# A change to a kernel

A Trainium2 kernel in raw Bass. Each change is traced through the code before it is run; then its result is given, and at the end why.

## The inputs

The reference program's inputs, by name, type and shape:

~~~text
x: float32 [16, 256, 128]
ctx_768: float32 [16, 64, 96]
mask_1x1xSxS2_bk0: bool [1, 1, 256, 64]
g_xattn: float32 [4]
g_ffn: float32 [4]
L0_xattn_Wq: float32 [128, 512]
L0_xattn_Wk: float32 [96, 512]
L0_xattn_Wv: float32 [96, 512]
L0_xattn_Wo: float32 [512, 128]
L0_xattn_bo: float32 [128]
L0_ffn_gate_w: float32 [8, 128]
L0_ffn_down_w: float32 [8, 64, 128]
L0_ffn_down_b: float32 [8, 64]
L0_ffn_up_w: float32 [8, 128, 64]
L0_ffn_up_b: float32 [8, 128]
L1_xattn_wq: float32 [128, 128]
L1_xattn_bq: float32 [128]
L1_xattn_wk: float32 [96, 128]
L1_xattn_bk: float32 [128]
L1_xattn_wv: float32 [96, 128]
L1_xattn_bv: float32 [128]
L1_xattn_wo: float32 [128, 128]
L1_xattn_bo: float32 [128]
L1_ffn_router_w: float32 [128, 8]
L1_ffn_router_b: float32 [8]
L1_ffn_we_gate: float32 [8, 128, 128]
L1_ffn_we_up: float32 [8, 128, 128]
L1_ffn_we_down: float32 [8, 128, 128]
L2_xattn_Wq: float32 [128, 1024]
L2_xattn_Wk: float32 [96, 1024]
L2_xattn_Wv: float32 [96, 1024]
L2_xattn_Wo: float32 [1024, 128]
L2_xattn_bo: float32 [128]
L2_ffn_gate_w: float32 [8, 128]
L2_ffn_gate_bias: float32 [8]
L2_ffn_w1: float32 [8, 128, 128]
L2_ffn_w3: float32 [8, 128, 128]
L2_ffn_w2: float32 [8, 128, 128]
L2_ffn_sw1: float32 [256, 128]
L2_ffn_sw3: float32 [256, 128]
L2_ffn_sw2: float32 [128, 256]
L3_xattn_ln_gamma: float32 [128]
L3_xattn_ln_beta: float32 [128]
L3_xattn_Wq: float32 [128, 1024]
L3_xattn_Wkv: float32 [96, 2048]
L3_xattn_Wo: float32 [1024, 128]
L3_xattn_bo: float32 [128]
L3_ffn_clip_x: float32 [1]
L3_ffn_clip_down: float32 [1]
L3_ffn_w_gate: float32 [352, 128]
L3_ffn_w_up: float32 [352, 128]
L3_ffn_w_down: float32 [128, 352]
~~~

## The kernel

This version passes the check below. Parts that the changes do not touch are left out, as marked.

~~~python
from contextlib import ExitStack
import concourse.bass as bass
from concourse import mybir
F32 = mybir.dt.float32
# ... lines 5 to 10 stand in the diff
ds = bass.ds
P = 128
BATCHES = 16
SEQ = 256
D = 128
KEYS = 64
DC = 96
TILES = BATCHES * SEQ // P
BANK = 512
# ... lines 20 to 26 stand in the diff
BIG = 3e38
class Layer:
    def __init__(self, l, H, dh, K, before):
        self.l, self.H, self.dh, self.K, self.scale = l, H, dh, K, dh ** -0.5
# ... lines 31 to 41 left out
ATTN = []
# ... lines 43 to 48 left out
class Signals:
    def __init__(self, sem):
        self.x_loaded = sem("x_loaded")
        self.small_loaded = sem("small_loaded")
# ... lines 53 to 56 left out
        self.f0_loaded = sem("f0_loaded")
# ... lines 58 to 79 left out
        self.bq_made = sem("bq_made")
# ... lines 81 to 98 left out
        self.out_done = sem("out_done")
# ... lines 100 to 106 left out
        self.xT2_evac = sem("xT2_evac")
        self.ctx_b_done = sem("ctx_b_done")
        self.g_done = sem("g_done")
# ... lines 110 to 139 stand in the diff
        self.w2_evac = sem("w2_evac")
        self.gu_done = sem("gu_done")
# ... lines 142 to 170 left out
def opening(step):
    for t in OPENING:
        step(t, t % 4, t // 4)
def beside(step, t, between):
    step(t, t % 4, t // 4, between)
# ... lines 176 to 189 left out
def done(eng, sem, n):
    if not isinstance(n, int) or n >= 0:
        eng.wait_ge(sem, n + 1)
# ... lines 193 to 198 left out
def flamingo_program(nc, io):
    with ExitStack() as ctx:
        def sb(name, shape, dt=F32):
            return ctx.enter_context(nc.sbuf_tensor(name, shape, dt))
        def ps(name, shape, dt=F32):
            return ctx.enter_context(nc.psum_tensor(name, shape, dt))
        def sem(name):
            return ctx.enter_context(nc.semaphore(name))
        S = [ps("S0", [P, 1024]), ps("S1", [P, 1024])]
        PT = ps("PT", [P, 1024])
        GV = ps("GV", [P, BANK])
        OX = ps("OX", [P, BANK])
# ... lines 211 to 216 left out
        xnT = sb("xnT", [P, TILES * P])
        ctxT = sb("ctxT", [P, BATCHES * KEYS])
        arena = sb("arena", [P, 12288])
        probs = arena[:, 0:4096].rearrange("p (n c) -> p n c", n=4)
        G = arena[:, 4096:8192].rearrange("p (n c) -> p n c", n=4)
# ... lines 222 to 232 left out
        ident = sb("ident", [P, P])
        ident_bf = sb("ident_bf", [P, P], BF16)
        ones = sb("ones", [P, P])
# ... lines 236 to 238 left out
        tg = sb("tg", [P, 8])
# ... lines 240 to 262 left out
        xn2 = sb("xn2", [P, 2, D])
        nmax = sb("nmax", [P, 2, 16])
# ... lines 265 to 286 stand in the diff
        rb = sb("rb", [P, TILES, 8])
        oh1 = sb("oh1", [P, TILES, 8])
        oh2 = sb("oh2", [P, TILES, 8])
        m1 = sb("m1", [P, TILES])
        m2 = sb("m2", [P, TILES])
        r1 = sb("r1", [P, TILES])
        r2 = sb("r2", [P, TILES])
        xn2T = ra[:, :, :].rearrange("p t e -> p (t e)").rearrange("p (n t) -> p n t", n=2)
        gate = sb("gate", [P, TILES, 10])
        moe1 = sb("moe1", [P, 3, 8, P])
# ... lines 297 to 304 stand in the diff
        w_high = sb("w_high", [P, 2 * 10 * P], F32R)
        w_low = sb("w_low", [P, 2 * 10 * P], F32R)
        hid = arena[:, 1024:2048].rearrange("p (a t) -> p a t", a=2)
# ... lines 308 to 337 left out
        def _(sp):
            def load(dst, src, sm):
                sp.dma_start(dst, src).then_inc(sm, 16)
            def attention_weights(a):
# ... lines 342 to 352 left out
                else:
                    sp.dma_start(wk_in[0:DC, 0:w], io[f"L{l}_xattn_{nm[1]}"]).then_inc(s.attn_w_loaded, 16)
                    sp.dma_start(wv_in[0:DC, 0:w], io[f"L{l}_xattn_{nm[2]}"]).then_inc(s.attn_w_loaded, 16)
                sp.dma_start(wo_in[:, 0:w].rearrange("p (c n) -> p c n", n=D),
                             io[f"L{l}_xattn_{nm[3]}"].rearrange("(c p) n -> p c n", p=P)).then_inc(s.attn_w_loaded, 16)
# ... lines 358 to 369 left out
            for l in range(1, 4):
                load(bo_in[:, l, :], io[f"L{l}_xattn_bo"].partition_broadcast(P), s.small_loaded)
            load(ln_g[:, :], io["L3_xattn_ln_gamma"].rearrange("(p a) -> p a", a=1), s.small_loaded)
            load(ln_b[:, :], io["L3_xattn_ln_beta"].rearrange("(p a) -> p a", a=1), s.small_loaded)
# ... lines 374 to 387 stand in the diff
            for n, w in enumerate(("w1", "w3", "w2")):
                load(moe2_in[:, n, 0:8, :], io["L2_ffn_" + w].rearrange("e f d -> f e d"), s.f2_loaded)
            load(moe2_in[:, 0, 8:10, :], io["L2_ffn_sw1"].rearrange("(e f) d -> f e d", f=P), s.f2_loaded)
# ... lines 391 to 401 left out
            for n in range(2):
                sp.wait_ge(stored[n], 16 * (GROUPS // 2))
        W_LOADS = [64, 160, 224, 288]
        @block.gpsimd
        def _(pool):
# ... lines 407 to 417 left out
            pool.affine_select(out=ident[:, :], in_=ident[:, :], compare_op=ALU.not_equal, fill=1.0, base=0,
                               pattern=[[-1, P]], channel_multiplier=1).then_inc(s.consts2, 1)
            pool.affine_select(out=hmask[:, :], in_=hmask[:, :], compare_op=ALU.is_ge, fill=0.0, base=0,
                               pattern=[[-8, 16]], channel_multiplier=1).then_inc(s.consts2, 1)
# ... lines 422 to 425 left out
            def attention(a):
                steps_of_layer = sum(TILES * (1 if b.l != 3 else 6) for b in ATTN[:a.l])
                per = 6 if a.l == 3 else 1
                def step(t, r, i, between=None):
# ... lines 430 to 468 left out
                    if a.l == 1 and r % 2 == 0 and is_batch(b):
                        par = ((r + 4) // 2) % 2
                        done(pool, s.scores_done, a.tile0 + 2 * b - 3)
                        src = kT[:, ds(b * KEYS, KEYS)].unsqueeze(1).to_broadcast([P, 16, KEYS])
# ... lines 473 to 476 left out
            def split(high, low, src, sm, n):
                pool.tensor_copy(high, src).then_inc(sm, 1)
                pool.wait_ge(sm, n + 1)
# ... lines 480 to 486 stand in the diff
                for g in range(2):
                    split_tokens(l, g, slice(g, g + 1))
                with pool.Fori(2, GROUPS) as g:
                    pool.wait_ge(s.gu_done, E * g + (K0 - E))
                    split_tokens(l, g, ds(g % 2, 1))
            pool.wait_ge(s.consts2, 4)
            pool.wait_ge(s.ctxT_evac, 2)
# ... lines 494 to 518 stand in the diff
            opening(step)
            steps(pool, step)
# ... lines 521 to 541 left out
            for g in range(2, GROUPS):
                xg = xnT[:, g * BANK:(g + 1) * BANK]
                done(pool, s.x_scaled, g)
                pool.tensor_scalar(xg, xg, MAGIC + QMAX, MAGIC - QMAX - 1.0, ALU.min, ALU.max).then_inc(s.xq_clamped, 1)
            over_partitions(1)
            def add_y(g, r):
                done(pool, s.y_mul, g)
                pool.tensor_tensor(x[:, ds(4 * g, 4), :], y[:, r, :, :], x[:, ds(4 * g, 4), :], ALU.add).then_inc(s.y_done, 1)
# ... lines 550 to 555 left out
        def _(act):
            for q in range(2):
                act.wait_ge(s.ctxT_done, q + 1)
                act.activation(ctxT[0:DC, BANK * q:BANK * q + BANK], S[0][0:DC, BANK * q:BANK * q + BANK], ACT.Copy).then_inc(s.ctxT_evac, 1)
            def gates():
                act.wait_ge(s.gates_loaded, GATES)
# ... lines 562 to 568 stand in the diff
                    act.wait_ge(s.wt_done, n + 1)
                    act.activation(wT[:, c, 0:P + 2 * K], wT_bank(c)[:, 0:P + 2 * K], ACT.Copy).then_inc(s.wt_evac, 1)
                if between:
                    between()
                if a.small:
# ... lines 574 to 579 stand in the diff
                        if out is M and a.small:
                            continue
                        act.wait_ge(s.m_done if out is M else s.mn_done, (a.md0 if out is M else a.mn0) + q + 1)
                        by_parity = out[0:K, 8 * q:8 * q + 8, :].rearrange("p (c e) d -> p e c d", e=2)
                        for e in range(2):
                            ins = act.activation(by_parity[:, e, :, :], banks[e][0:K, :].rearrange("p (c d) -> p c d", d=D), func, scale=scale)
                        ins.then_inc(sm, 1)
            def attention(a):
                routed, rt0 = a.l in (1, 2), TILES * (a.l - 1)
                def step(t, r, i, between=None):
                    n = t + 1
                    if is_tile(n):
                        done(act, s.sub_done, a.tile0 + n)
                        pr = probs[:, (r + 1) % 4, 0:a.H * KEYS]
                        act.activation(pr, pr, ACT.Exp).then_inc(s.exp_done, 1)
                    n = t + 3
                    if is_tile(n):
# ... lines 597 to 600 left out
                        dst = xT[:, (r + 3) % 2, :]
# ... lines 602 to 606 left out
                    if is_tile(n):
                        done(act, s.xT2_done, a.tile0 + n)
                        dst = xn2T[:, (r + 1) % 2, :] if routed else xnT[:, ds(n * P, P)]
# ... lines 610 to 614 left out
                    def filled(k):
                        if r % 2 == 1:
# ... lines 617 to 621 left out
                            dst = G[:, ds(2 * (pair % 2), 2), 256 * kk:256 * kk + 256]
# ... lines 623 to 635 left out
                    if is_tile(n):
                        for k in range(a.halves):
                            done(act, s.turned, a.half0 + a.halves * n + k)
                            done(act, s.out_done, a.tile0 + n - 2)
                            act.activation(pT[:, r % 2, BANK * k:BANK * k + BANK], PT[:, BANK * k:BANK * k + BANK],
                                           ACT.Copy).then_inc(s.turned_evac, 1)
                    if a.small and is_tile(t + 3):
                        done(act, s.q1_done, t + 3)
                        done(act, s.scores_done, a.tile0 + t + 1)
                        act.activation(qT[:, (r + 3) % 2, :], GV[:, 0:P], ACT.Identity, scale=a.scale, bias=bq_scaled[:, :]).then_inc(s.q1_evac, 1)
# ... lines 646 to 648 left out
                    if routed and is_tile(t - 3):
                        act.wait_ge(s.xT2_evac, a.tile0 + t - 2)
                        act.activation(xnT[:, ds((t - 3) * P, P)], xn2T[:, (r + 1) % 2, :], ACT.Copy).then_inc(s.xnT_copied, 1)
                return step
            prep(ATTN[0], gates)
# ... lines 654 to 687 stand in the diff
                    done(act, s.gu_done, k)
                    done(act, s.hid_done, k - 2)
                    act.activation(silu[:, e % 2, :], S[0][:, BANK * (e % 2):BANK * (e % 2) + BANK], ACT.Silu).then_inc(s.silu_done, 1)
# ... lines 691 to 695 left out
                for e in range(0, E, 2):
                    k = K0 + E * (GROUPS - 1) + e
                    one(k, e)
                    if e in OPENING_EXPERT:
# ... lines 700 to 708 stand in the diff
                act.activation(r2[:, :], r1[:, :], ACT.Exp).then_inc(s.route_exp, 1)
            prep(ATTN[2], second_exp)
            step2 = attention(ATTN[2])
            moe(1, step2)
            steps(act, step2)
            for q in range(8):
                act.wait_ge(s.w2_done, q + 1)
                n = P * min(4, 30 - 4 * q)
                dst = w_high[:, BANK * q:BANK * q + n] if q < 5 else moe2_down[:, 4 * q - 20:min(4 * q - 16, 10), :].rearrange("p e n -> p (e n)")
                act.activation(dst, S[0][:, BANK * (q % 2):BANK * (q % 2) + n], ACT.Copy).then_inc(s.w2_evac, 1)
            act.wait_ge(s.route_step, ROUTE["exp2_ready"])
            act.activation(ra[:, :, :], lg[:, :, :], ACT.Exp).then_inc(s.route_exp, 1)
# ... lines 721 to 724 left out
            for q in range(3):
                act.wait_ge(s.q_done, q + 1)
                act.activation(wq3[:, q, :, :].rearrange("p c n -> p (c n)"), S[q % 2][:, 0:384], ACT.Copy).then_inc(s.q_evac, 1)
# ... lines 728 to 730 left out
            def gate3(g):
                act.activation(xnT[:, ds(g * BANK, BANK)], xnT[:, ds(g * BANK, BANK)], ACT.Identity,
                               scale=sx[:, 1:2], bias=magic[:, :]).then_inc(s.x_scaled, 1)
            def integers_x(g):
# ... lines 735 to 738 left out
                act.activation(xq[:, ds(g, 1), :].rearrange("p a t -> p (a t)"), xnT[:, ds(g * BANK, BANK)], ACT.Identity,
                               bias=neg_magic[:, :]).then_inc(s.xq_made, 1)
            def silu_of(g, c):
                done(act, s.gu3_done, 3 * g + c)
                done(act, s.h3_done, 3 * (g - 1) + c)
                src = S[0][:, BANK * c:BANK * c + BANK] if c < 2 else PT[:, 0:BANK]
# ... lines 745 to 777 left out
        def _(dve):
            dve.memset(ctxT[DC:P, :], 1.0).then_inc(s.ctx_ones, 1)
            def prep(a):
                if a.l:
                    dve.wait_ge(s.add_row_made, 2 * a.l)
                dve.tensor_scalar(add_row[:, :], bo_in[:, a.l, :], tg[:, a.l:a.l + 1], 1.0 / a.H, ALU.mult, ALU.mult).then_inc(s.add_row_made, 1)
                dve.wait_ge(s.add_row_made, 2 * a.l + 1)
                row = N[DC:DC + 1, 0:a.H, :]
                bias = add_row[DC:DC + 1, :].unsqueeze(1).to_broadcast([1, a.H, D])
                if a.small:
                    dve.wait_ge(s.n_evac, a.mn0 + a.H // 8)
                    dve.tensor_tensor(row, row, bias, ALU.add).then_inc(s.add_row_made, 1)
                else:
                    dve.tensor_copy(row, bias).then_inc(s.add_row_made, 1)
            def attention(a):
                H = a.H
# ... lines 794 to 861 left out
            def top2(n, p, L, A, B, one, two, v1, v2, t1):
                bc = lambda v: v.unsqueeze(2).to_broadcast([p, n, 8])
                rv = rev[0:p, :].unsqueeze(1).to_broadcast([p, n, 8])
                route(dve.tensor_reduce(v1, L, AX.X, ALU.max))
                route(dve.tensor_tensor(A, L, bc(v1), ALU.is_equal))
                route(dve.tensor_tensor(A, A, rv, ALU.mult))
                route(dve.tensor_reduce(t1, A, AX.X, ALU.max))
                route(dve.tensor_tensor(one, A, bc(t1), ALU.is_equal))
                route(dve.scalar_tensor_tensor(out=B, in0=one, scalar=-BIG, in1=L, op0=ALU.mult, op1=ALU.add))
                route(dve.tensor_reduce(v2, B, AX.X, ALU.max))
                route(dve.tensor_tensor(A, B, bc(v2), ALU.is_equal))
                route(dve.tensor_tensor(A, A, rv, ALU.mult))
                route(dve.tensor_reduce(t1, A, AX.X, ALU.max))
                route(dve.tensor_tensor(two, A, bc(t1), ALU.is_equal))
            def at(name):
                assert ROUTE[name] == route_count[0], (name, route_count[0])
# ... lines 878 to 883 left out
            dve.wait_ge(s.small_loaded, SMALL)
# ... lines 885 to 891 left out
            steps(dve, step)
# ... lines 893 to 944 stand in the diff
            q = link(dve, s.q_step, [0])
            q(dve.tensor_reduce(q_max[:, 0:6], q_in[:, 0:2, :, :].rearrange("p a c d -> p (a c) d"), AX.X, ALU.max, apply_absolute_value=True))
# ... lines 947 to 950 left out
            q(dve.reciprocal(q_inv[:, 0:7], q_max[:, 0:7]))
            q(dve.tensor_scalar(row_d[:, :], ident[:, :], q_max[:, 6:7], tg[:, 7:8], ALU.mult, ALU.mult))
# ... lines 953 to 967 stand in the diff
            def moe(l, step):
# ... lines 969 to 1084 left out
            def scale_h(g):
                hv = hid3[:, 0:2, g * BANK:(g + 1) * BANK]
                dve.tensor_scalar(hv, hv, sx[:, 3:4], MAGIC, ALU.mult, ALU.add).then_inc(s.h_scaled, 1)
            def clamp_h(g):
                hv = hq[:, g % 2, :, :]
# ... lines 1090 to 1106 left out
        def _(pe):
            def mm(out, lhsT, rhs, start=True, stop=True):
                return pe.matmul(out, lhsT, rhs, start=start, stop=stop)
# ... lines 1110 to 1116 left out
            for n in range(8):
                ins = pe.transpose(S[0][0:DC, P * n:P * n + P], ctx_in[:, n, :], ident[:, :])
# ... lines 1119 to 1125 stand in the diff
                    pe.wait_ge(s.ctxT_evac, 2)
                for c in range(a.wchunks):
                    if c >= 4:
                        pe.wait_ge(s.wt_evac, a.prep0 + c - 3)
                    if c == 2 and a.l == 3:
                        pe.wait_ge(s.w2_evac, 8)
                        pe.wait_ge(s.w2_low, 5)
                    o = wT_bank(c)
                    pe.transpose(o[:, 0:P], wq_in[:, c * P:c * P + P], ident[:, :])
                    pe.transpose(o[:, P:P + K], wk_in[0:K, c * P:c * P + P], ident[0:K, 0:K])
                    pe.transpose(o[:, P + K:P + 2 * K], wv_in[0:K, c * P:c * P + P], ident[0:K, 0:K]).then_inc(s.wt_done, 1)
                pe.wait_ge(s.wt_evac, a.prep0 + min(a.wchunks, 4))
# ... lines 1138 to 1143 stand in the diff
                             for h in range(8 * q, 8 * q + 8)]
                    if q == 1:
                        pe.wait_ge(s.wt_evac, a.prep0 + a.wchunks)
                    if not a.small:
                        for h, cols, rows in heads:
                            ins = mm(m_banks[q][h % 2][0:K, cols], wT[rows, h // 2, P:P + K], wT[rows, h // 2, 0:P])
                        ins.then_inc(s.m_done, 1)
                    for h, cols, rows in heads:
                        if a.small:
                            ins = mm(n_banks[q][h % 2][0:K, cols], kvm[:, h, :], wo_in[:, 0:P])
                        else:
                            c = h // 2
                            ins = mm(n_banks[q][h % 2][0:K, cols], wT[rows, c, P + K:P + 2 * K], wo_in[rows, c * P:c * P + P])
                    ins.then_inc(s.mn_done, 1)
                if a.l == 0:
                    keep_busy(WARM_MN, S[0])
                pe.wait_ge(s.m_evac, a.mn0 + a.H // 8)
                pe.wait_ge(s.n_evac, a.mn0 + a.H // 8)
            def attention(a):
                H, K = a.H, a.K
                routed, rt0 = a.l in (1, 2), TILES * (a.l - 1)
                def step(t, r, i, between=None):
                    n = t + 2
                    if is_tile(n):
                        T, p = a.tile0 + n, r % 2
# ... lines 1169 to 1277 left out
                    if a.small and is_tile(t + 3):
# ... lines 1279 to 1283 left out
                        mm(GV[:, 0:P], wq1, xT[:, (r + 3) % 2, :]).then_inc(s.q1_done, 1)
# ... lines 1285 to 1295 left out
            step = attention(ATTN[0])
            opening(step)
# ... lines 1298 to 1368 stand in the diff
                        done(pe, sm, k - 2)
                        cols = slice(P * (E * n + e), P * (E * n + e) + P)
# ... lines 1371 to 1437 left out
            def gate_up3(g):
                done(pe, s.xq_made, g)
                rhs = xq[:, ds(g, 1), :].rearrange("p a t -> p (a t)")
                for c in range(3):
# ... lines 1442 to 1444 left out
                    mm(S[1][:, BANK * c:BANK * c + BANK] if c < 2 else PT[:, BANK:2 * BANK], wq3[:, 1, c, :], rhs).then_inc(s.gu3_done, 1)
# ... lines 1446 to 1457 left out
            pe.wait_ge(s.h3_done, 3 * GROUPS)
            down3(0, 0)
            down3(1, 1)
            with pe.Fori(1, 4) as i:
# ... lines 1462 to 1479 stand in the diff
def kernel(**inputs):
    import numpy as np
    import concourse.bacc as bacc
# ... lines 1483 to 1490 stand in the diff
    flamingo_program(nc, io)
    got = run_bass_kernel_spmd(nc, [arrays], core_ids=[0])
    return got.results[0]["out"]
~~~

## The check

Each version is built for the chip and then run in the instruction-level simulator with its race detector on. The run must end, and the outputs must be finite and agree with the reference within bounds. A version can fail by a data race, a semaphore race, a deadlock, NaN or inf, wrong values, a read of memory that it has not written, or a refusal by the build. The simulator fills memory that was never written with NaN and refuses most reads of bytes that still belong to an earlier tile. The race detector takes semaphore waits and drains, with what follows from them, as order. Queue order serves between TensorE's matmuls and transposes, except in the row-tile case below; on another engine it does not order a compute instruction's write after an earlier compute instruction's read, whatever the distance. It also counts as data races, when nothing orders them, two engines on one PSUM bank and 32-partition quadrant, reads included; two matmuls from different row tiles of one tiling mode into one bank and quadrant; and two Pool instructions in which different Q7 cores both read or both write the same 16 partitions, the cores being counted from each operand's start partition. A wait on an engine's compute instruction covers its earlier compute instructions. Most reads of SBUF or PSUM bytes last written under another tensor's name are refused, padding included.

## Change 1, to the kernel above

~~~diff
--- before.py
+++ after.py
@@ -5,6 +5,7 @@
 BF16 = mybir.dt.bfloat16
 F32R = mybir.dt.float32r
 U8 = mybir.dt.uint8
+I32 = mybir.dt.int32
 ALU = mybir.AluOpType
 ACT = mybir.ActivationFunctionType
 AX = mybir.AxisListType
@@ -20,7 +21,8 @@
 GROUPS = TILES // 4
 EPS = 1e-5
 EXPERTS = 8
-UP0 = 2 * EXPERTS * P
+BN = 64
+OPENING_BATCH = {12: -5, 13: -4, 14: -3}
 MAGIC = 12582912.0
 QMAX = 127.0
 NEG = -1e30
@@ -110,30 +112,26 @@
         self.g_evac = sem("g_evac")
         self.v_done = sem("v_done")
         self.v_evac = sem("v_evac")
-        self.w0_done = sem("w0_done")
-        self.w0_evac = sem("w0_evac")
-        self.w0_low = sem("w0_low")
         self.f0_logits = sem("f0_logits")
-        self.f0_lg = sem("f0_lg")
         self.f0_exp = sem("f0_exp")
-        self.f0_router_T = sem("f0_router_T")
+        self.f0_picks_T = sem("f0_picks_T")
+        self.f0_gates_T = sem("f0_gates_T")
+        self.f0_idx = sem("f0_idx")
         self.f0_T_evac = sem("f0_T_evac")
         self.f0_cols = sem("f0_cols")
+        self.f0_cols_evac = sem("f0_cols_evac")
+        self.wd_made = sem("wd_made")
+        self.wu_made = sem("wu_made")
         self.up0_done = sem("up0_done")
         self.act0_done = sem("act0_done")
-        self.gated0_done = sem("gated0_done")
         self.down0_done = sem("down0_done")
         self.x0_done = sem("x0_done")
         self.router_done = sem("router_done")
         self.router_evac = sem("router_evac")
         self.xnT_copied = sem("xnT_copied")
-        self.sel_step = sem("sel_step")
         self.w2_low = sem("w2_low")
         self.route_exp = sem("route_exp")
         self.route_step = sem("route_step")
-        self.gwT_done = sem("gwT_done")
-        self.gwT_evac = sem("gwT_evac")
-        self.gates_made = sem("gates_made")
         self.x_split = sem("x_split")
         self.w_split = sem("w_split")
         self.w2_done = sem("w2_done")
@@ -265,22 +263,20 @@
         zsum = sb("zsum", [P, 2, 16])
         zinv = sb("zinv", [P, 2, 16])
         pT = sb("pT", [P, 2, 1024])
-        w0 = sb("w0", [P, 8, P])
-        h0 = arena[:, 0:4096].rearrange("p (a j t) -> p a j t", a=2, j=4)
-        db_in = sb("db_in", [4, P])
+        wd_all = sb("wd_all", [P, EXPERTS * BN])
+        wd_sel = arena[:, 2048:4096].rearrange("p (b c) -> p b c", b=BATCHES)
+        wu_sel = arena[:, 8192:10240].rearrange("p (b d) -> p b d", b=BATCHES)
+        h0 = arena[:, 7168:8192].rearrange("p (a t) -> p a t", a=4)
+        db_in = sb("db_in", [8, BN])
         upb_in = sb("upb_in", [8, D])
-        gw_in = sb("gw_in", [8, 2, D])
-        gw_db = sb("gw_db", [P, 20])
-        gwT = gw_db[:, 0:16].rearrange("p (a e) -> p a e", a=2)
-        db_col = gw_db[:, 16:20]
+        gwT = sb("gwT", [P, 2, 8])
         router_w = sb("router_w", [P, 8])
         router_b = sb("router_b", [P, 8])
         gbias = sb("gbias", [P, 8])
         pooled = sb("pooled", [P, BATCHES])
-        sel_e = pT[0:8, 0, 0:512].rearrange("p (j n) -> p j n", j=4)
-        w0T = sb("w0T", [8, BATCHES])
-        w0col = sb("w0col", [P, 4, BATCHES])
-        w0bias = arena[0:8, 8192:10240].rearrange("p (b d) -> p b d", b=BATCHES)
+        picks0 = sb("picks0", [1, 2, BATCHES], I32)
+        w0T = sb("w0T", [8, 3, BATCHES])
+        w0col = sb("w0col", [P, 2, BATCHES])
         rev = sb("rev", [P, 8])
         lg = sb("lg", [P, TILES, 8])
         ra = sb("ra", [P, TILES, 8])
@@ -297,8 +293,7 @@
         moe2_flat = sb("moe2_flat", [P, 5120])
         moe2_in = moe2_flat[:, 0:3840].rearrange("p (a e n) -> p a e n", a=3, e=10)
         moe2_down = moe2_flat[:, 3840:5120].rearrange("p (e n) -> p e n", e=10)
-        down_in = moe2_flat[:, 3840:4352].rearrange("p (j d) -> p j d", j=4)
-        up_in = moe2_flat[:, 4352:4864].rearrange("p (j n) -> p j n", j=4)
+        wu_all = moe2_flat[:, 3840:4864]
         silu = arena[:, 0:1024].rearrange("p (a t) -> p a t", a=2)
         xh = sb("xh", [P, 2, BANK], F32R)
         xl = sb("xl", [P, 2, BANK], F32R)
@@ -374,14 +369,14 @@
             load(bq_in[:, :], io["L1_xattn_bq"].rearrange("(p a) -> p a", a=1), s.small_loaded)
             load(router_b[:, :], io["L1_ffn_router_b"].partition_broadcast(P), s.small_loaded)
             load(gbias[:, :], io["L2_ffn_gate_bias"].partition_broadcast(P), s.small_loaded)
-            load(gw_in[:, 0, :], io["L0_ffn_gate_w"], s.small_loaded)
-            load(gw_in[:, 1, :], io["L2_ffn_gate_w"], s.small_loaded)
+            load(gwT[:, :, :].rearrange("p a e -> p (a e)"), io["gates_T"], s.small_loaded)
             load(mask_in[:, :, :], io["mask_1x1xSxS2_bk0"].rearrange("a b (h p) k -> p (a b h) k", p=P), s.small_loaded)
             sp.wait_ge(s.consts2, 4)
-            load(down_in[:, :, :], io["L0_ffn_down_w"].rearrange("(j e) c d -> (e c) j d", e=2), s.f0_loaded)
-            load(up_in[:, :, :].rearrange("p j (e c) -> p (j e) c", e=2), io["L0_ffn_up_w"].rearrange("e d c -> d e c"), s.f0_loaded)
+            load(wd_all[:, :], io["L0_down_T"], s.f0_loaded)
+            for n in range(2):
+                load(wu_all[BN * n:BN * n + BN, :], io["L0_up_T"], s.f0_loaded)
             load(upb_in[:, :], io["L0_ffn_up_b"], s.f0_loaded)
-            load(db_in[:, :], io["L0_ffn_down_b"].rearrange("(j e) c -> j (e c)", e=2), s.f0_loaded)
+            load(db_in[:, :], io["L0_ffn_down_b"], s.f0_loaded)
             for n, w in enumerate(("we_gate", "we_up", "we_down")):
                 load(moe1[:, n, :, :], io["L1_ffn_" + w].rearrange("e d f -> d e f"), s.f1_loaded)
             load(router_w[:, :], io["L1_ffn_router_w"], s.f1_loaded)
@@ -480,7 +475,7 @@
                 pool.tensor_tensor(low, src, high.bitcast(F32), ALU.subtract).then_inc(sm, 1)
             def split_tokens(l, g, par):
                 split(xh[:, par, :].rearrange("p a t -> p (a t)"), xl[:, par, :].rearrange("p a t -> p (a t)"),
-                      xnT[:, ds(g * BANK, BANK)], s.x_split, 2 * (GROUPS * l + g))
+                      xnT[:, ds(g * BANK, BANK)], s.x_split, 2 * (GROUPS * (l - 1) + g))
             def moe_splits(l):
                 E, K0 = ffn_tiles[l], k0[l]
                 pool.wait_ge(s.xnT_copied, TILES * l)
@@ -494,25 +489,19 @@
             step = attention(ATTN[0])
             opening(step)
             steps(pool, step)
-            pool.wait_ge(s.out_done, TILES)
-            pool.memset(sel_e[:, :, :], 1.0).then_inc(s.sel_step, 1)
-            pool.wait_ge(s.sel_step, 1)
-            pool.affine_select(out=sel_e[:, :, :], in_=sel_e[:, :, :], compare_op=ALU.is_ge, fill=0.0, base=0,
-                               pattern=[[P, 4], [1, P]], channel_multiplier=-64).then_inc(s.sel_step, 1)
-            pool.wait_ge(s.sel_step, 2)
-            pool.affine_select(out=sel_e[:, :, :], in_=sel_e[:, :, :], compare_op=ALU.is_ge, fill=0.0, base=63,
-                               pattern=[[-P, 4], [-1, P]], channel_multiplier=64).then_inc(s.sel_step, 1)
-            pool.wait_ge(s.xT2_evac, TILES)
-            for g in range(2):
-                split_tokens(0, g, slice(g, g + 1))
             pool.wait_ge(s.g_done, ATTN[1].gfill0)
             pool.wait_ge(s.attn_w_loaded, W_LOADS[1])
             pool.tensor_copy(wq1, wq_in[:, 0:P]).then_inc(s.wq1_copied, 1)
+            pool.wait_ge(s.out_done, TILES)
+            pool.wait_ge(s.f0_loaded, F0)
+            pool.wait_ge(s.f0_idx, 1)
+            for b in range(BATCHES):
+                for k in range(2):
+                    e = pool.value_load(picks0[0:1, k, b:b + 1], min_val=0, max_val=EXPERTS - 1)
+                    ins = pool.tensor_copy(wd_sel[:, b, BN * k:BN * k + BN], wd_all[:, ds(e * BN, BN)])
+                ins.then_inc(s.wd_made, 1)
             pool.wait_ge(s.f1_loaded, 64)
             split(w_high[:, 0:2 * EXPERTS * P], w_low[:, 0:2 * EXPERTS * P], moe1[:, 0:2, :, :].rearrange("p a e n -> p (a e n)"), s.w_split, 0)
-            with pool.Fori(2, GROUPS) as g:
-                pool.wait_ge(s.up0_done, 4 * g - 4)
-                split_tokens(0, g, ds(g % 2, 1))
             pool.wait_ge(s.m_evac, ATTN[2].mn0)
             pool.wait_ge(s.mn_done, ATTN[2].mn0)
             step = attention(ATTN[1])
@@ -562,7 +551,7 @@
                 act.activation(tg[:, :], gates_in[:, :], ACT.Tanh).then_inc(s.tg_made, 1)
                 act.activation(sig[:, :], clip_in[:, :], ACT.Exp, scale=-1.0).then_inc(s.sig_exp, 1)
                 act.wait_ge(s.tg_made, 1)
-            def prep(a, between=None):
+            def prep(a, between=None, columns=None):
                 K = a.K
                 for c in range(a.wchunks):
                     n = a.prep0 + c
@@ -574,6 +563,8 @@
                     for q in range(2):
                         act.wait_ge(s.kT_done, q + 1)
                         act.activation(kT[:, BANK * q:BANK * q + BANK], S[0][:, BANK * q:BANK * q + BANK], ACT.Copy).then_inc(s.m_evac, 1)
+                if columns:
+                    columns()
                 for q in range(a.H // 8):
                     for out, banks, sm, func, scale in ((M, m_banks[q], s.m_evac, ACT.Copy, a.scale),
                                                         (N, n_banks[q], s.n_evac, ACT.Identity, tg[0:K, a.l:a.l + 1])):
@@ -654,34 +645,29 @@
             step = attention(ATTN[0])
             opening(step)
             steps(act, step)
-            for q in range(2):
-                act.wait_ge(s.w0_done, q + 1)
-                dst = w_high[:, UP0:UP0 + BANK] if q == 0 else w0[:, 4:8, :].rearrange("p j n -> p (j n)")
-                act.activation(dst, S[0][:, BANK * q:BANK * q + BANK], ACT.Copy).then_inc(s.w0_evac, 1)
-            act.wait_ge(s.gwT_done, 1)
-            act.activation(gw_db[:, :], GV[:, 0:20], ACT.Copy).then_inc(s.gwT_evac, 1)
-            act.wait_ge(s.f0_logits, 1)
-            act.activation(lg[0:16, 0, :], OX[0:16, 0:8], ACT.Copy, scale=1.0 / SEQ).then_inc(s.f0_lg, 1)
             act.wait_ge(s.route_step, ROUTE["exp0_ready"])
-            act.activation(ra[0:16, 0, :], lg[0:16, 1, :], ACT.Exp).then_inc(s.f0_exp, 1)
-            prep(ATTN[1])
-            act.wait_ge(s.f0_router_T, 1)
-            act.activation(w0T[:, :], OX[0:8, 0:BATCHES], ACT.Copy).then_inc(s.f0_T_evac, 1)
-            act.wait_ge(s.f0_cols, 1)
-            act.activation(w0col[:, :, :].rearrange("p j b -> p (j b)"), GV[:, 0:64], ACT.Copy).then_inc(s.f0_T_evac, 1)
-            act.wait_ge(s.f0_loaded, 64)
-            def gelu(g, r):
-                for j in range(4):
-                    done(act, s.up0_done, 4 * g + j)
-                    if j == 0:
-                        done(act, s.down0_done, g - 2)
-                    act.activation(h0[:, r, j, :], S[j // 2][:, BANK * (j % 2):BANK * (j % 2) + BANK], ACT.Gelu,
-                                   bias=db_col[:, j:j + 1]).then_inc(s.act0_done, 1)
-            gelu(0, 0)
-            gelu(1, 1)
-            with act.Fori(1, 4) as i:
-                gelu(2 * i, 0)
-                gelu(2 * i + 1, 1)
+            act.activation(lg[0:16, 1, :], lg[0:16, 0, :], ACT.Exp, accum_out=r1[0:16, 0:1]).then_inc(s.f0_exp, 1)
+            def second_exp0():
+                act.wait_ge(s.route_step, ROUTE["second0_ready"])
+                act.activation(r2[0:16, 0:1], m2[0:16, 0:1], ACT.Exp).then_inc(s.f0_exp, 1)
+            def columns0():
+                act.wait_ge(s.f0_gates_T, 1)
+                act.activation(w0T[:, :, :].rearrange("p a b -> p (a b)"), PT[0:8, 0:3 * BATCHES], ACT.Copy).then_inc(s.f0_T_evac, 1)
+                act.wait_ge(s.f0_cols, 1)
+                act.activation(w0col[:, :, :].rearrange("p a b -> p (a b)"), PT[:, BANK:BANK + 2 * BATCHES], ACT.Copy).then_inc(s.f0_cols_evac, 1)
+            prep(ATTN[1], second_exp0, columns0)
+            step1 = attention(ATTN[1])
+            def gelu(b):
+                done(act, s.up0_done, b)
+                done(act, s.down0_done, b - 4)
+                act.activation(h0[:, b % 4, :], S[b // 2 % 2][:, BANK * (b % 2):BANK * (b % 2) + SEQ], ACT.Gelu,
+                               bias=w0col[:, 1, b:b + 1]).then_inc(s.act0_done, 1)
+            act.wait_ge(s.bq_made, 1)
+            for b in range(BATCHES):
+                if b in OPENING_BATCH:
+                    beside(step1, OPENING_BATCH[b], lambda: gelu(b))
+                else:
+                    gelu(b)
             def moe(l, step):
                 E, K0 = ffn_tiles[l], k0[l]
                 def one(k, e):
@@ -700,9 +686,6 @@
                         beside(step, OPENING_EXPERT[e], lambda: one(k + 1, e + 1))
                     else:
                         one(k + 1, e + 1)
-            act.wait_ge(s.bq_made, 1)
-            step1 = attention(ATTN[1])
-            opening(step1)
             steps(act, step1)
             def second_exp():
                 act.wait_ge(s.route_step, ROUTE["exp1_ready"])
@@ -893,52 +876,57 @@
             dve.wait_ge(s.xT2_evac, TILES)
             route(dve.tensor_reduce(pooled[:, :], token_sum[:, :].rearrange("p (b t) -> p b t", b=BATCHES), AX.X, ALU.add))
             at("pooled")
-            dve.wait_ge(s.w0_evac, 1)
-            dve.tensor_tensor(w_low[:, UP0:UP0 + BANK], S[0][:, 0:BANK], w_high[:, UP0:UP0 + BANK].bitcast(F32),
-                              ALU.subtract).then_inc(s.w0_low, 1)
-            dve.wait_ge(s.f0_lg, 1)
-            L, E0, G0, Z0 = lg[0:16, 0:1, :], lg[0:16, 1:2, :], ra[0:16, 0:1, :], lg[0:16, 2:3, :]
-            u = lambda v: v[0:16, 0:1]
-            bc0 = lambda v: u(v).unsqueeze(2).to_broadcast([16, 1, 8])
-            route(dve.tensor_reduce(u(m1), L, AX.X, ALU.max))
-            route(dve.tensor_tensor(E0, L, bc0(m1), ALU.subtract))
+            dve.wait_ge(s.f0_logits, 1)
+            E0, A0, B0, Z0 = lg[0:16, 0, :], rb[0:16, 0, :], rb[0:16, 1, :], lg[0:16, 2, :]
+            one, two, rv = oh1[0:16, 0, :], oh2[0:16, 0, :], rev[0:16, :]
+            first, second, total, e2 = (v[0:16, 0:1] for v in (m1, m2, r1, r2))
+            W12, T12 = lg[0:16, 3, 0:2], lg[0:16, 3, 2:4]
+            route(dve.tensor_reduce(first, OX[0:16, 0:8], AX.X, ALU.max))
+            route(dve.tensor_scalar(E0, OX[0:16, 0:8], first, 1.0 / SEQ, ALU.subtract, ALU.mult))
             at("exp0_ready")
+            route(dve.scalar_tensor_tensor(out=A0, in0=E0, scalar=0.0, in1=rv, op0=ALU.is_equal, op1=ALU.mult))
+            route(dve.tensor_reduce(T12[:, 0:1], A0, AX.X, ALU.max))
+            route(dve.tensor_scalar(one, A0, T12[:, 0:1], None, ALU.is_equal))
+            route(dve.scalar_tensor_tensor(out=B0, in0=one, scalar=-BIG, in1=E0, op0=ALU.mult, op1=ALU.add))
+            route(dve.tensor_reduce(second, B0, AX.X, ALU.max))
+            at("second0_ready")
+            route(dve.scalar_tensor_tensor(out=A0, in0=B0, scalar=second, in1=rv, op0=ALU.is_equal, op1=ALU.mult))
+            route(dve.tensor_reduce(T12[:, 1:2], A0, AX.X, ALU.max))
+            at("picked0")
+            route(dve.tensor_scalar(two, A0, T12[:, 1:2], None, ALU.is_equal))
+            dve.wait_ge(s.f0_exp, 2)
+            route(dve.scalar_tensor_tensor(out=total, in0=total, scalar=1e-8, in1=e2, op0=ALU.mult, op1=ALU.add))
+            route(dve.tensor_scalar(total, total, 1.0, None, ALU.add))
+            route(dve.reciprocal(first, total))
+            route(dve.tensor_scalar(W12[:, 0:1], first, tg[0:16, 4:5], None, ALU.mult))
+            route(dve.tensor_tensor(W12[:, 1:2], W12[:, 0:1], e2, ALU.mult))
+            route(dve.tensor_scalar(Z0, one, W12[:, 0:1], None, ALU.mult))
+            route(dve.scalar_tensor_tensor(out=Z0, in0=two, scalar=W12[:, 1:2], in1=Z0, op0=ALU.mult, op1=ALU.add))
+            for k in range(2):
+                route(dve.tensor_scalar(ra[0:16, 2 * k:2 * k + 2, :].rearrange("p a e -> p (a e)"), ident[0:16, 0:16], W12[:, k:k + 1], None, ALU.mult))
+            at("gates0")
+            dve.wait_ge(s.f0_picks_T, 1)
+            dve.tensor_scalar(picks0[:, :, :].rearrange("p a b -> p (a b)"), PT[0:1, 64:96], -1.0, 8.0, ALU.mult, ALU.add).then_inc(s.f0_idx, 1)
             a1 = ATTN[1]
             dve.tensor_scalar(bq_scaled[:, :], bq_in[:, :], a1.scale, None, ALU.mult).then_inc(s.bq_made, 1)
             dve.wait_ge(s.wt_evac, a1.prep0 + 1)
             dve.tensor_tensor(kvm[:, :, :], wT[:, 0, P + a1.K:P + 2 * a1.K].unsqueeze(1).to_broadcast([P, 16, a1.K]),
                               hmask[:, :].unsqueeze(2).to_broadcast([P, 16, a1.K]), ALU.mult).then_inc(s.kvm_made, 1)
-            dve.wait_ge(s.f0_exp, 1)
-            route(dve.tensor_reduce(u(r1), G0, AX.X, ALU.add))
-            route(dve.reciprocal(u(r2), u(r1)))
-            route(dve.tensor_tensor(Z0, G0, bc0(r2), ALU.mult))
-            top2(1, 16, Z0, rb[0:16, 0:1, :], rb[0:16, 1:2, :], oh1[0:16, 0:1, :], oh2[0:16, 0:1, :], u(m1), u(m2), u(r1))
-            route(dve.tensor_tensor(u(r1), u(m1), u(m2), ALU.add))
-            route(dve.tensor_scalar(u(r1), u(r1), 1e-8, None, ALU.add))
-            route(dve.reciprocal(u(r2), u(r1)))
-            route(dve.tensor_tensor(oh1[0:16, 0:1, :], oh1[0:16, 0:1, :], oh2[0:16, 0:1, :], ALU.add))
-            route(dve.tensor_tensor(Z0, Z0, oh1[0:16, 0:1, :], ALU.mult))
-            route(dve.tensor_scalar(Z0, Z0, u(r2), tg[0:16, 4:5], ALU.mult, ALU.mult))
-            at("gates0")
-            dve.wait_ge(s.f0_T_evac, 1)
-            dve.wait_ge(s.f0_loaded, 64)
-            dve.tensor_tensor(w0bias[:, :, :], upb_in[:, :].unsqueeze(1).to_broadcast([8, BATCHES, D]),
-                              w0T[:, :].unsqueeze(2).to_broadcast([8, BATCHES, D]), ALU.mult).then_inc(s.gates_made, 1)
-            dve.wait_ge(s.f0_T_evac, 2)
-            def scale0(g, r):
-                for j in range(4):
-                    done(dve, s.act0_done, 4 * g + j)
-                    for q in range(2):
-                        hv = h0[:, r, j, 256 * q:256 * q + 256]
-                        ins = dve.tensor_scalar(hv, hv, w0col[:, j, ds(2 * g + q, 1)], None, ALU.mult)
-                    ins.then_inc(s.gated0_done, 1)
-            def add0(g, r):
-                done(dve, s.down0_done, g)
-                xg = x[:, ds(4 * g, 4), :].rearrange("p t d -> p (t d)")
-                dve.tensor_tensor(xg, PT[:, BANK * r:BANK * r + BANK], xg, ALU.add).then_inc(s.x0_done, 1)
-            scale0(0, 0)
-            scale0(1, 1)
-            add0(0, 0)
+            dve.wait_ge(s.f0_loaded, F0)
+            dve.wait_ge(s.f0_idx, 1)
+            dve.wait_ge(s.f0_cols_evac, 1)
+            def up_weights(b):
+                for k in range(2):
+                    rows = slice(BN * k, BN * k + BN)
+                    e = dve.value_load(picks0[0:1, k, b:b + 1], min_val=0, max_val=EXPERTS - 1)
+                    ins = dve.tensor_scalar(wu_sel[rows, b, :], wu_all[rows, ds(e * D, D)], w0col[rows, 0, b:b + 1], None, ALU.mult)
+                ins.then_inc(s.wu_made, 1)
+            def add0(b):
+                done(dve, s.down0_done, b)
+                xb = x[:, 2 * b:2 * b + 2, :].rearrange("p t d -> p (t d)")
+                dve.tensor_tensor(xb, PT[:, BANK * (b % 2):BANK * (b % 2) + SEQ], xb, ALU.add).then_inc(s.x0_done, 1)
+            for b in range(3):
+                up_weights(b)
             prep(ATTN[1])
             dve.wait_ge(s.f3_loaded, 80)
             dve.wait_ge(s.sig_exp, 1)
@@ -953,15 +941,18 @@
             q(dve.tensor_scalar(sig[:, :], sig[:, :], 1.0, None, ALU.add))
             q(dve.reciprocal(sig[:, :], sig[:, :]))
             q(dve.tensor_scalar(sig[:, :], sig[:, :], 1.0 / QMAX, None, ALU.mult))
-            with dve.Fori(1, 4) as i:
-                scale0(2 * i, 0)
-                add0(2 * i - 1, 1)
-                scale0(2 * i + 1, 1)
-                add0(2 * i, 0)
             step1 = attention(ATTN[1])
-            opening(step1)
-            add0(GROUPS - 1, 1)
-            dve.wait_ge(s.x0_done, GROUPS)
+            for b in range(BATCHES):
+                def batch():
+                    if b + 3 < BATCHES:
+                        up_weights(b + 3)
+                    add0(b)
+                if b in OPENING_BATCH:
+                    dve.wait_ge(s.x0_done, b)
+                    beside(step1, OPENING_BATCH[b], batch)
+                else:
+                    batch()
+            dve.wait_ge(s.x0_done, BATCHES)
             steps(dve, step1)
             def bct(v):
                 return v.unsqueeze(2).to_broadcast([P, TILES, 8])
@@ -1119,7 +1110,7 @@
                 if n % 4 == 3:
                     ins.then_inc(s.ctxT_done, 1)
             keep_busy(WARM_WEIGHTS, OX)
-            def prep(a):
+            def prep(a, between=None):
                 K = a.K
                 pe.wait_ge(s.attn_w_loaded, W_LOADS[a.l])
                 if a.l == 0:
@@ -1138,6 +1129,7 @@
                 if a.small:
                     for q in range(2):
                         mm(S[0][:, BANK * q:BANK * q + BANK], wk_in[0:K, 0:P], ctxT[0:K, BANK * q:BANK * q + BANK]).then_inc(s.kT_done, 1)
+                    between()
                     pe.wait_ge(s.kvm_made, 1)
                 for q in range(a.H // 8):
                     heads = [(h, slice(P * (h // 2 % 4), P * (h // 2 % 4) + P), slice(64 * (h % 2), 64 * (h % 2) + 64))
@@ -1298,71 +1290,60 @@
             steps(pe, step)
             pe.wait_ge(s.mask_made, 5)
             pe.wait_ge(s.xT2_evac, TILES)
-            pe.wait_ge(s.f0_loaded, 64)
+            pe.wait_ge(s.f0_loaded, F0)
             pe.wait_ge(s.small_loaded, SMALL)
-            for q in range(2):
-                for j in range(4):
-                    src = down_in[:, j, :] if q == 0 else up_in[:, j, :]
-                    ins = pe.transpose(S[0][:, BANK * q + P * j:BANK * q + P * j + P], src, ident[:, :])
-                ins.then_inc(s.w0_done, 1)
-            for n in range(2):
-                ins = pe.transpose(GV[:, 8 * n:8 * n + 8], gw_in[:, n, :], ident[0:8, 0:8])
-            pe.transpose(GV[:, 16:20], db_in[:, :], ident[0:4, 0:4]).then_inc(s.gwT_done, 1)
-            pe.wait_ge(s.gwT_evac, 1)
             pe.wait_ge(s.route_step, ROUTE["pooled"])
             mm(OX[0:16, 0:8], pooled[:, :], gwT[:, 0, :]).then_inc(s.f0_logits, 1)
-            pe.wait_ge(s.w0_evac, 2)
-            pe.wait_ge(s.w0_low, 1)
-            pe.wait_ge(s.f0_lg, 1)
-            prep(ATTN[1])
-            pe.wait_ge(s.route_step, ROUTE["gates0"])
-            pe.transpose(OX[0:8, 0:BATCHES], lg[0:16, 2, :], ident[0:16, 0:16]).then_inc(s.f0_router_T, 1)
-            pe.wait_ge(s.f0_T_evac, 1)
-            pe.wait_ge(s.sel_step, 3)
-            for j in range(4):
-                ins = mm(GV[:, 16 * j:16 * j + 16], sel_e[:, j, :], w0T[:, :])
-            ins.then_inc(s.f0_cols, 1)
-            def up0(g, r):
-                pe.wait_ge(s.x_split, 2 * g + 2)
-                for j in range(4):
-                    done(pe, s.act0_done, 4 * (g - 1) + j)
-                    o = S[j // 2][:, BANK * (j % 2):BANK * (j % 2) + BANK]
-                    cols = slice(UP0 + P * j, UP0 + P * j + P)
-                    mm(o, w_low[:, cols], xh[:, r, :], stop=False)
-                    mm(o, w_high[:, cols], xl[:, r, :], start=False, stop=False)
-                    mm(o, w_high[:, cols], xh[:, r, :], start=False).then_inc(s.up0_done, 1)
-            def down0(g, r):
-                done(pe, s.gated0_done, 4 * g + 3)
-                done(pe, s.x0_done, g - 2)
-                for q in range(4):
-                    o = PT[:, BANK * r + P * q:BANK * r + P * q + P]
-                    for j in range(4):
-                        mm(o, h0[:, r, j, P * q:P * q + P], w0[:, 4 + j, :], start=(j == 0), stop=False)
-                    ins = mm(o, ones[0:8, :], w0bias[:, ds(2 * g + q // 2, 1), :].rearrange("p a d -> p (a d)"), start=False)
+            def gates0():
+                pe.wait_ge(s.route_step, ROUTE["picked0"])
+                for k in range(2):
+                    ins = pe.transpose(PT[0:1, 64 + 16 * k:80 + 16 * k], lg[0:16, 3, 2 + k:3 + k], ident[0:16, 0:16])
+                ins.then_inc(s.f0_picks_T, 1)
+                pe.wait_ge(s.route_step, ROUTE["gates0"])
+                for n, v in enumerate((oh1[0:16, 0, :], oh2[0:16, 0, :], lg[0:16, 2, :])):
+                    ins = pe.transpose(PT[0:8, 16 * n:16 * n + 16], v, ident[0:16, 0:16])
+                ins.then_inc(s.f0_gates_T, 1)
+                pe.wait_ge(s.f0_T_evac, 1)
+                for k in range(2):
+                    rows = slice(BN * k, BN * k + BN)
+                    mm(PT[rows, BANK:BANK + 16], ones[0:16, 0:BN], ra[0:16, 2 * k:2 * k + 2, :].rearrange("p a e -> p (a e)"))
+                    ins = mm(PT[rows, BANK + 16:BANK + 32], db_in[:, :], w0T[:, k, :])
+                ins.then_inc(s.f0_cols, 1)
+            prep(ATTN[1], gates0)
+            pe.wait_ge(s.f0_cols_evac, 1)
+            def up0(b):
+                pe.wait_ge(s.wd_made, b + 1)
+                done(pe, s.act0_done, b - 4)
+                mm(S[b // 2 % 2][:, BANK * (b % 2):BANK * (b % 2) + SEQ], wd_sel[:, b, :], xnT[:, SEQ * b:SEQ * b + SEQ]).then_inc(s.up0_done, 1)
+            def down0(b):
+                o = BANK * (b % 2)
+                pe.wait_ge(s.wu_made, b + 1)
+                done(pe, s.act0_done, b)
+                done(pe, s.x0_done, b - 2)
+                mm(PT[:, o:o + SEQ].rearrange("p (q d) -> p q d", q=2), w0T[:, 2, b:b + 1].to_broadcast([8, P]),
+                   upb_in[:, :].unsqueeze(1).to_broadcast([8, 2, D]), stop=False)
+                for q in range(2):
+                    ins = mm(PT[:, o + P * q:o + P * q + P], h0[:, b % 4, P * q:P * q + P], wu_sel[:, b, :], start=False)
                 ins.then_inc(s.down0_done, 1)
-            up0(0, 0)
-            up0(1, 1)
-            pe.wait_ge(s.gates_made, 1)
-            down0(0, 0)
-            up0(2, 0)
-            down0(1, 1)
-            up0(3, 1)
-            down0(2, 0)
-            with pe.Fori(2, 4) as i:
-                up0(2 * i, 0)
-                down0(2 * i - 1, 1)
-                up0(2 * i + 1, 1)
-                down0(2 * i, 0)
-            down0(GROUPS - 1, 1)
             pe.wait_ge(s.wq1_copied, 1)
             step1 = attention(ATTN[1])
-            opening(step1)
-            pe.wait_ge(s.x0_done, GROUPS)
+            for b in range(3):
+                up0(b)
+            for b in range(BATCHES):
+                def batch():
+                    if b + 3 < BATCHES:
+                        up0(b + 3)
+                    down0(b)
+                if b in OPENING_BATCH:
+                    beside(step1, OPENING_BATCH[b], batch)
+                else:
+                    batch()
+            pe.wait_ge(s.x0_done, BATCHES)
             def moe(l, step, down_w):
                 E, K0 = ffn_tiles[l], k0[l]
                 def gate_up(k, g, e):
                     if e == 0:
-                        pe.wait_ge(s.x_split, 2 * GROUPS * l + 2 * g + 2)
+                        pe.wait_ge(s.x_split, 2 * GROUPS * (l - 1) + 2 * g + 2)
                     par = slice(g % 2, g % 2 + 1) if isinstance(g, int) else ds(g % 2, 1)
                     high, low = (v[:, par, :].rearrange("p a t -> p (a t)") for v in (xh, xl))
                     for n, sm in enumerate((s.silu_done, s.hid_done)):
@@ -1462,18 +1443,19 @@
                 for r in range(2):
                     down3(2 * i + r, r)
 GATES = 5 * 16
-SMALL = 11 * 16
+SMALL = 10 * 16
+F0 = 5 * 16
 WARM_UP, WARM_WEIGHTS, WARM_MN, WARM_DRAIN = 8, 2, 6, 2
-ROUTE = {"pooled": 1, "exp0_ready": 3, "gates0": 23, "exp1_ready": 36, "exp2_ready": 45}
+ROUTE = {"pooled": 1, "exp0_ready": 3, "second0_ready": 8, "picked0": 10, "gates0": 20, "exp1_ready": 33, "exp2_ready": 42}
 Q3 = {"inverses": 6, "weights": 10, "x_scale": 3, "h_scale": 3 + GROUPS + 2}
 _INS = ["x", "ctx_768", "mask_1x1xSxS2_bk0", "g_xattn", "g_ffn",
         "L0_xattn_Wq", "L0_xattn_Wk", "L0_xattn_Wv", "L0_xattn_Wo", "L0_xattn_bo",
-        "L0_ffn_gate_w", "L0_ffn_down_w", "L0_ffn_down_b", "L0_ffn_up_w", "L0_ffn_up_b",
+        "L0_ffn_down_b", "L0_ffn_up_b",
         "L1_xattn_wq", "L1_xattn_bq", "L1_xattn_wk", "L1_xattn_bk", "L1_xattn_wv", "L1_xattn_bv",
         "L1_xattn_wo", "L1_xattn_bo",
         "L1_ffn_router_w", "L1_ffn_router_b", "L1_ffn_we_gate", "L1_ffn_we_up", "L1_ffn_we_down",
         "L2_xattn_Wq", "L2_xattn_Wk", "L2_xattn_Wv", "L2_xattn_Wo", "L2_xattn_bo",
-        "L2_ffn_gate_w", "L2_ffn_gate_bias", "L2_ffn_w1", "L2_ffn_w3", "L2_ffn_w2", "L2_ffn_sw1", "L2_ffn_sw3",
+        "L2_ffn_gate_bias", "L2_ffn_w1", "L2_ffn_w3", "L2_ffn_w2", "L2_ffn_sw1", "L2_ffn_sw3",
         "L2_ffn_sw2",
         "L3_xattn_ln_gamma", "L3_xattn_ln_beta", "L3_xattn_Wq", "L3_xattn_Wkv", "L3_xattn_Wo", "L3_xattn_bo",
         "L3_ffn_clip_x", "L3_ffn_clip_down", "L3_ffn_w_gate", "L3_ffn_w_up", "L3_ffn_w_down"]
@@ -1483,8 +1465,15 @@
     from concourse.bass_utils import run_bass_kernel_spmd
     nc = bacc.Bacc("TRN2", target_bir_lowering=False, num_devices=1)
     arrays, io = {}, {}
+    laid_out = {
+        "gates_T": np.concatenate([np.asarray(inputs["L0_ffn_gate_w"]).T, np.asarray(inputs["L2_ffn_gate_w"]).T], axis=1),
+        "L0_down_T": np.asarray(inputs["L0_ffn_down_w"]).transpose(2, 0, 1).reshape(D, EXPERTS * BN),
+        "L0_up_T": np.asarray(inputs["L0_ffn_up_w"]).transpose(2, 0, 1).reshape(BN, EXPERTS * D),
+    }
     for name in _INS:
-        a = np.ascontiguousarray(inputs[name])
+        laid_out[name] = inputs[name]
+    for name in laid_out:
+        a = np.ascontiguousarray(laid_out[name])
         arrays[f"in_{name}"] = a
         io[name] = nc.dram_tensor(f"in_{name}", a.shape, mybir.dt.from_np(a.dtype), kind="ExternalInput").ap()
     io["out"] = nc.dram_tensor("out", (BATCHES, SEQ, D), F32, kind="ExternalOutput").ap()
~~~

### Trace

1. The diff, hunk by hunk.
 - Header: `I32`; `UP0` goes, `BN = 64` and `OPENING_BATCH` come.
 - Signals: `w0_*`, `f0_lg`, `f0_router_T`, `sel_step`, `gwT_*`, `gates_made`, `gated0_done` go; `f0_picks_T`, `f0_gates_T`, `f0_idx`, `f0_cols_evac`, `wd_made`, `wu_made` come.
 - Buffers: `wd_all`, `wd_sel` (arena 2048:4096), `wu_sel` (8192:10240), `h0` (7168:8192), `picks0` int32, `w0T` with 3 rows, `w0col` with 2, `wu_all` over `moe2_flat` 3840:4864.
 - Loads: `gates_T`, `L0_down_T`, `L0_up_T` twice, `db_in` as [8, 64].
 - Pool: the layer-0 token split goes; expert copies into `wd_sel` come; the `x_split` base shifts.
 - ACT: softmax with `accum_out`, `second_exp0`, `columns0` (reads both PT banks), `gelu` per batch.
 - DVE: new routing chain from OX, `picks0` from PT, `up_weights`, `add0` per batch.
 - PE: `gates0` inside `prep`, `up0`/`down0` per batch in S0, S1 and PT.
 - Constants: `SMALL`, `F0`, `ROUTE`; host-side transposes.

2. Load counts. `small_loaded` loses two `gw_in` loads and gains one, so 11 becomes 10 and `SMALL = 10 * 16` agrees. `f0_loaded`: `wd_all`, `wu_all` twice, `upb_in`, `db_in` make five, and `F0 = 5 * 16` agrees.

3. Route counts. pooled 1; reduce 2; tensor_scalar 3 (`exp0_ready`). A0 4, T12 5, one 6, B0 7, second 8 (`second0_ready`). A0 9, T12 10 (`picked0`). two 11, total 12 and 13, reciprocal 14, W12 15 and 16, Z0 17 and 18, `ra` 19 and 20 (`gates0`). All agree. The next constant was gates0 + 13 = 36 and is now 20 + 13 = 33, which agrees.

4. Routing arithmetic. With p1 = 1/Z and p2 = e2/Z, the weight p1/(p1+p2+1e-8) equals 1/(1 + e2 + 1e-8·Z). The code forms `total*1e-8 + e2`, then adds 1, then takes the reciprocal. E0 is 0 at the maximum, so `is_equal 0.0` times `rev` marks it. The fill of `rev` is left out; 8 − `T12` is the index if `rev` runs 8 down to 1. The values look right.

5. Does the handshake between PE, ACT and DVE in `prep(ATTN[1])` deadlock? DVE stops at `f0_exp` 2. ACT gives the second increment in `second_exp0`, after the `wt_evac` loop, which needs only PE's transposes. PE then does the two kT matmuls and enters `gates0()`, waiting for `picked0` = 10, which DVE passes before `f0_exp` 2. PE increments `f0_picks_T`, then waits for route 20. DVE reaches 20, then waits for `f0_picks_T` 1, already given or coming. `kvm_made` follows on DVE and PE waits for it after `gates0()`. There is no cycle.

6. PT in `gates0`, with real columns. PT is [128, 1024] fp32, two banks of 512 columns. The pick transposes write `PT[0:1, 64 + 16 * k:80 + 16 * k]`, columns 64:96, partition 0: bank 0, quadrant 0. The gate transposes write `PT[0:8, 16 * n:16 * n + 16]`, columns 0:48, partitions 0:8: also bank 0, quadrant 0. The page "PSUM — Partial Sum Buffer" of the Trainium skill states that two engines on one bank and quadrant collide even at disjoint columns.

7. Who reads the picks, and when? DVE: `dve.wait_ge(s.f0_picks_T, 1)`, then `dve.tensor_scalar(picks0..., PT[0:1, 64:96], -1.0, 8.0, ...).then_inc(s.f0_idx, 1)`. This stands after `at("gates0")`, so after route operation 20 has been issued. PE's gate transposes are released by `pe.wait_ge(s.route_step, ROUTE["gates0"])`, which is that same operation 20. Is there a wait from the DVE read to PE's transposes? The lines between are the `gates0` wait and the three transposes; neither names `f0_idx`. `route_step` 20 is raised by the instruction before the read, so it does not cover it. In the other direction `f0_picks_T` is raised before PE's gate transposes, so it does not order them before the read.

8. By hand: operation 20 completes at time T. PE, already waiting, starts the transpose of `oh1` into PT[0:8, 0:16]. DVE, with `f0_picks_T` already 1, starts its read of PT[0:1, 64:96] at about the same T. Both touch bank 0, quadrant 0, and no chain of waits connects them. This is an unordered PE write against a DVE read in one bank and quadrant.

9. The same read against ACT. `columns0` waits for `f0_gates_T` and reads `PT[0:8, 0:48]`. `f0_gates_T` comes from PE, which does not wait for `f0_idx`, so the ACT read and the DVE read of bank 0 are unordered too. The check counts reads against reads, so this is a second pair. The later writes of PT bank 0 by `down0` are ordered: `wu_made` comes after DVE's own wait on `f0_idx` 1.

10. OX. PE formerly waited on `f0_lg` before `prep(ATTN[1])`; now DVE reads `OX[0:16, 0:8]` at operations 2 and 3 with no such wait. The first transposes of `prep` go to `wT_bank(c)`, whose definition is left out, so no verdict is drawn from it. The later `n_banks` writes come after `kvm_made`, which DVE raises after operation 3.

11. Expert copies. Pool reads `picks0` after `f0_idx` 1, and `wd_all` after `F0`; `wd_sel` is over `probs`, freed by `out_done` TILES. `h0` covers slot 3 of G; the opening fills are partly left out. PE's `up0(0)` waits for `wd_made` 1; `up0(4)` waits for `act0_done` 1 before reusing S0 bank 0; `up0(15)` waits for 12. `gelu(4)` waits for `down0_done` 1 before reusing `h0` slot 0. `add0` of b − 2 frees the PT half for `down0(b)`. These ring counts close.

12. Operand legality. `wu_all[64:128]` and `w0col[64:128]` start in the same quadrant as the output. The column matmuls write partitions 0:64 and 64:128 from rows at partition 0, one row tile, and nothing accumulates across them. The broadcast lhsT has step 0 and eight rows; nothing printed rules it out. Space shrinks: `w0` (4 KiB) goes and `wd_all` (2 KiB) comes.

13. Weighing. Counts, handshakes and values hold on the printed lines. The DVE read of the picks in PT bank 0 has no order with PE's gate transposes released by the operation just before it, nor with ACT's read. That lack of order is present on every schedule and is met during layer 0's routing. `wT_bank` on OX remains a possible second. The forecast is a data race by PSUM bank conflict.

Verdict before the run: it fails with a data race (chance of passing: 5 in 100).

### Result

The version failed with a data race.

~~~text
PsumBankConflict: PSUM bank conflict (core 0): DVE READ(PT) and the earlier PE WRITE(PT) both use PSUM bank 4, partitions 0-31, and nothing orders them: the earlier instruction is PE instruction #521 and engine DVE is only synchronized with PE instructions through #518.
Prior Instruction I-9139 :  PE Matmult out=[dt.float32@PT_set+32:[[1024, 8], [1, 16]]] in=[dt.float32@ident_set:[[128, 16], [1, 16]], dt.float32@lg_set+16:[[256, 16], [1, 8]]] start_tensor_calc=True stop_tensor_calc=True is_transpose=True tile_size=(32, 32) tile_position=(0, 0)  update:S[f0_gates_T]++1
Current Instruction I-4977 : DVE TensorScalarPtr wait:S[f0_picks_T]>=1 out=[dt.int32@picks0_set:[[32, 1], [1, 32]]] in=[dt.float32@PT_set+64:[[1024, 1], [1, 32]], -1, 8] op0=AluOpType.mult reverse0=False op1=AluOpType.add reverse1=False apply_transpose=False is_tensor_scalar_addr=False is_scalar_tensor_tensor=False is_tensor_tensor_scan=False negate_second_output=False  update:S[f0_idx]++1
~~~

## Trying a fix

Steps 7 and 8 found this: PE #521 is the third gate transpose (`PT_set+32`, `f0_gates_T`), and #518 is the second pick transpose, all that `f0_picks_T` covers. PE needs a wait on `f0_idx` before #519, which also orders step 9's ACT read.

~~~diff
--- before.py
+++ after.py
@@ -1301,4 +1301,5 @@
                 ins.then_inc(s.f0_picks_T, 1)
                 pe.wait_ge(s.route_step, ROUTE["gates0"])
+                pe.wait_ge(s.f0_idx, 1)
                 for n, v in enumerate((oh1[0:16, 0, :], oh2[0:16, 0, :], lg[0:16, 2, :])):
                     ins = pe.transpose(PT[0:8, 16 * n:16 * n + 16], v, ident[0:16, 0:16])
~~~

The DVE read of the picks now ends before any gate transpose, and ACT's read follows through `f0_gates_T`. DVE needs only `f0_picks_T`, raised before PE's new wait, so no cycle forms, and no count changes. What may still show lies later: `h0` over slot 3 of `G` beside the opening steps of layer 1, whose fills are partly left out, and the batch ring in PT. That lowers the chance moderately. Chance of passing: 77 in 100.

The patched version stopped with an error in the simulator.

~~~text
RuntimeError: I-9180: start=False matmul into PT outside an open accumulation group in that PSUM bank (none started, already stopped, or the data belongs to another group): missing start=True?
~~~

### A second try, on top of the first

The first fault is gone: the run passes the gate transposes and stops at a second fault that it hid. `down0` opens one group over 256 columns with the bias matmul (`stop=False`). Then q = 0 accumulates into the first 128 with the default `stop=True`, and q = 1 adds to the other 128 with `start=False`. Counted on from I-9139 in steps of one, with the added wait, I-9180 is likely this q = 1 matmul of batch 0. It finds no open group, since q = 0 has already stopped it. The change set this off by merging the bias over both halves. Each half needs its own start and stop on the same columns, the form the earlier `down0` used; delaying the stop alone would leave groups of unequal extents.

~~~diff
--- before.py
+++ after.py
@@ -1322,8 +1322,8 @@
                 done(pe, s.act0_done, b)
                 done(pe, s.x0_done, b - 2)
-                mm(PT[:, o:o + SEQ].rearrange("p (q d) -> p q d", q=2), w0T[:, 2, b:b + 1].to_broadcast([8, P]),
-                   upb_in[:, :].unsqueeze(1).to_broadcast([8, 2, D]), stop=False)
                 for q in range(2):
-                    ins = mm(PT[:, o + P * q:o + P * q + P], h0[:, b % 4, P * q:P * q + P], wu_sel[:, b, :], start=False)
+                    half = PT[:, o + P * q:o + P * q + P]
+                    mm(half, w0T[:, 2, b:b + 1].to_broadcast([8, P]), upb_in[:, :], stop=False)
+                    ins = mm(half, h0[:, b % 4, P * q:P * q + P], wu_sel[:, b, :], start=False)
                 ins.then_inc(s.down0_done, 1)
             pe.wait_ge(s.wq1_copied, 1)
~~~

Each half now opens and closes its own group on equal columns. The second half's start clears the bits of the bank but not the data, and the first half is complete by then, so its sums stay. `down0_done` still rises once per batch, on the last matmul. The remaining risk is a third fault not yet reached: `h0` in the arena beside layer 1's opening, the PT ring, or the values of the new routing. Chance of passing: 77 in 100.

The patched version passed the check.

The pass bears out both hunks together; the patched version was not run on a chip. No run tested the second hunk without the first. The wait on `f0_idx` cures the race and gives up the overlap of the picks' read with the gate transposes. The second hunk gives up one bias matmul over both halves. "Each half needs its own start and stop" is too strong: q = 0 had joined the wider group, so its extent was no bar, and `stop=(q == 1)` may be another place to mend.

## Why change 1 failed

The rule of the first fault comes from the check and the PSUM page of the Trainium skill: two engines may not touch one bank and 32-partition quadrant unordered, whatever the columns. Before the change no picks were transposed into PSUM; ACT copied out the gate weights, the logits and the transposed gates, and PE waited for these copies through `gwT_evac`, `f0_lg` and `f0_T_evac`.

The rule of the second fault is the simulator's: in this kernel, for matmuls issued through `mm`, one with `start=False` must fall in an accumulation group still open in its bank, and `stop=True`, the default of `mm`, closes that group. The earlier `down0` kept each start and its stop on the same columns.

A chip is at risk from the first fault too. By the same page, colliding accesses raise `PSUM_COLLISION` and readers mostly get wrong data; here the value picks an expert. One instruction releases both sides, so overlap is plausible; not run. For the second, the page says that the last-matmul flag has no observable effect on hardware. By that, the merged form would give the same sums on a chip, since the bias matmul has set the bits of both halves; the second hunk only meets the simulator's rule.

The trace in hindsight. The forecast was right about the first failure; deciding steps 7 and 8 hold. PSUM bank 4 is PT's first bank. The second pair of step 9, ACT's read against the DVE read, was real in the code but not named by the message; in the patched version the same added wait orders it, through `f0_gates_T`. The trace did not meet the second fault: step 11 closed the ring counts of `down0`, but no step looked at the stop flag of its matmuls. The OX doubt of step 10 rested on the left-out `wT_bank`; those lines stand unchanged in the patched version, so the check found no fault there. Step 4 assumed the left-out fill of `rev`, and step 11 the partly left-out opening fills; the pass supports both.

To carry over. When a change puts two PSUM results into one bank and quadrant, check that waits order one engine's read of the first and another engine's write or read of the second; a semaphore raised by the instruction before that read does not cover the read. When it merges or splits matmuls of an accumulation group, check also which one carries the start and which the stop.
